# Transformer with banded and causal attention and expert-choice routed experts

A Trainium2 kernel in raw Bass, and a series of changes to it. Each change is traced through the code, then its result is given.

`embed` prepares the input rows, `tower` carries two sequences (streams `s` in `ST`) through banded-attention layers and one causal layer, and `choose` and `experts` select rows per expert and apply the expert networks. In `tower` a half-turn pairs the front `F` of one turn (projections, stacked bf16 queries and keys, first-pass scores and row maxima) with the back `K` of another (second-pass scores, exponentials, value products, feed-forward). Each stream owns four PSUM banks: PE writes them, the scalar and vector engines empty them, Pool computes powers, and the sync queue moves rows and weights. The second pass adds the mask on PE and subtracts the maximum through extra contraction rows, and a column of ones in `vaug` yields the denominator. Order comes from explicit semaphores, in each `Phase` one per key and stream, whose wait values `Phase.value` computes as the turn number times the increments per turn plus an offset.

## The inputs

The reference program's inputs, by name, type and shape:

~~~text
x: int32 [32, 256]
mask_BS_i1_0: int32 [32, 256]
L0_tok_emb_word: float32 [8000, 192]
L0_tok_emb_pos: float32 [1024, 192]
L0_tok_emb_ln_s: float32 [192]
L0_tok_emb_ln_b: float32 [192]
L0_tok_Wq: float32 [4, 192, 192]
L0_tok_bq: float32 [4, 192]
L0_tok_Wk: float32 [4, 192, 192]
L0_tok_bk: float32 [4, 192]
L0_tok_Wv: float32 [4, 192, 192]
L0_tok_bv: float32 [4, 192]
L0_tok_Wo: float32 [4, 192, 192]
L0_tok_bo: float32 [4, 192]
L0_tok_ln1_s: float32 [4, 192]
L0_tok_ln1_b: float32 [4, 192]
L0_tok_W1: float32 [4, 192, 768]
L0_tok_b1: float32 [4, 768]
L0_tok_W2: float32 [4, 768, 192]
L0_tok_b2: float32 [4, 192]
L0_tok_ln2_s: float32 [4, 192]
L0_tok_ln2_b: float32 [4, 192]
L0_attn_W_attn: float32 [192, 576]
L0_attn_b_attn: float32 [576]
L0_attn_W_proj: float32 [192, 192]
L0_attn_b_proj: float32 [192]
L0_ffn_gate_weight: float32 [16, 192]
L0_ffn_Wg: float32 [16, 768, 192]
L0_ffn_Wu: float32 [16, 768, 192]
L0_ffn_Wd: float32 [16, 192, 768]
L0_ffn_Ws_g: float32 [384, 192]
L0_ffn_Ws_u: float32 [384, 192]
L0_ffn_Ws_d: float32 [192, 384]
~~~

## The kernel

This version passes the check below. Parts that the changes do not touch are left out, as marked.

~~~python
import numpy as np
import concourse.bass as bass
from concourse import mybir
from collections import namedtuple
from contextlib import ExitStack
F32 = mybir.dt.float32
BF16 = mybir.dt.bfloat16
I32 = mybir.dt.int32
ALU = mybir.AluOpType
ACT = mybir.ActivationFunctionType
AX = mybir.AxisListType.X
P = 128
D = 192
DC = 96
NH = 12
DH = 16
S = 256
W = 64
T = S // P
FF = 768
FC = FF // P
FS = 384
FSC = FS // P
E = 16
NST = 2
SLOTS = 6
STK = P
XROW = D + E
NEG_BAND = -1.0e30
NEG_KEY = -1.0e30
NEG_START = -3.0e38
M_FLOOR = -4.0e9
SCALE = 0.25
ST = (0, 1)
BAND_COLS = [(0, 0, 192), (192, 64, 192)]
CAUSAL_Q = [(0, 0, 128), (128, 0, 256)]
CAUSAL_K = [(0, 0, 256), (256, 128, 128)]
SCOLS = 384
TOK_FRONT_LINKS = 5
TOK_BACK_LINKS = 10
CAUSAL_FRONT_LINKS = 9
CAUSAL_BACK_LINKS = 6
Turn = namedtuple("Turn", "s it pair wf wb")
Plan = namedtuple("Plan", "input qk proj v h1 up res stats mean center norm")
TOK_PLAN = Plan(input=1, qk=3, proj=2, v=6, h1=8, up=9, res=1, stats=2, mean=2, center=3, norm=4)
CAUSAL_PLAN = Plan(input=0, qk=1, proj=2, v=12, h1=10, up=12, res=2, stats=3, mean=4, center=5, norm=6)
LAG = 2
def constants():
    def cols(ranges, fn):
        m = np.zeros((P, SCOLS), np.float32)
        for t, (c, f0, w) in enumerate(ranges):
            part = (t * P + np.arange(P))[:, None]
            free = (f0 + np.arange(w))[None, :]
            m[:, c:c + w] = fn(part, free)
        return m
    band = lambda a, b: np.where(np.abs(a - b) <= W, 0.0, NEG_BAND)
    masks = np.stack([
        cols(BAND_COLS, band),
        cols(BAND_COLS, band),
        cols(CAUSAL_Q, lambda q, k: np.where(k <= q, 0.0, NEG_BAND)),
        cols(CAUSAL_K, lambda k, q: np.where(k <= q, 0.0, NEG_BAND)),
# ... lines 62 to 88 left out
def wait_apart(eng, sem, value, held, held_value):
    eng.lower_val(value)
    eng.wait_ge(held, held_value)
    eng.wait_ge(sem, value)
class Semaphores:
    def __init__(self, nc):
        self.nc, self.all = nc, []
    def __call__(self, name):
        self.all.append(self.nc.alloc_semaphore(name))
        return self.all[-1]
    def lift(self, sems):
        for s in sems:
            self.nc.sync.sem_inc(s, 1)
        self.nc.all_engine_barrier()
    def close(self):
        self.nc.clear_and_free_semaphores(self.all)
        self.nc.all_engine_barrier()
        self.all = []
class Phase:
    def __init__(self, sems, counts, tag, lifted):
        self.n, self.lifted = counts, lifted
        self.sem = {k: [sems(f"{tag}_{k}{s}") for s in ST] for k in counts}
        sems.lift([x for k in lifted for x in self.sem[k]])
    def value(self, key, it, k=None):
        n = self.n[key]
        return it * n + ((n if k is None else k) + (key in self.lifted))
    def wait(self, eng, key, s, it, k=None):
        assert k != 0 or key in self.lifted, key
        eng.wait_ge(self.sem[key][s], self.value(key, it, k))
    def wait_apart(self, eng, key, s, it, k, held, held_value):
        wait_apart(eng, self.sem[key][s], self.value(key, it, k), held, held_value)
    def inc(self, ins, key, s):
        ins.then_inc(self.sem[key][s], 16 if key in ("h_in", "am_in", "h_st", "x_st", "y_st", "s_st") else 1)
def build(nc, a, out, B, L, V):
    ctx = ExitStack()
    with ctx:
        N = B * S
        NT = N // P
        PAIRS = B // NST
        NIT = L * PAIRS
        CAP = N // E * 2
        hbuf = nc.dram_tensor("hbuf", [(L + 1) * N + NST * S, D], F32, kind="Internal").ap()
        xs = nc.dram_tensor("xs", [N, XROW], F32, kind="Internal").ap()
        sd = nc.dram_tensor("sd", [E, N], F32, kind="Internal").ap()
        am_d = nc.dram_tensor("am_d", [B + NST, S], F32, kind="Internal").ap()
        ids_d = nc.dram_tensor("ids_d", [E, CAP], I32, kind="Internal").ap()
# ... lines 135 to 138 left out
def embed(nc, a, hbuf, am_d, B, V, HROWS):
    N = B * S
    NT = N // P
    G = 4
    STEPS = NT // G
    PAST = 2
    MASK_LINKS = 15
    with ExitStack() as ctx:
        sb = lambda name, shape, dt: ctx.enter_context(nc.sbuf_tensor("emb_" + name, shape, dt))
# ... lines 148 to 162 left out
        PADW = S + 2 * W
# ... lines 164 to 171 left out
        def _(sp):
            sp.dma_start(ids_raw[:], a["x"].rearrange("b (t p) -> p (b t)", p=P), allow_slow_non_contiguous=True).then_inc(in_sem, 16)
            sp.dma_start(pos[:], a["emb_pos"].rearrange("(t p) d -> p t d", p=P)).then_inc(row_sem, 16)
            sp.dma_start(lnw[:], a["emb_ln"].to_broadcast([P, 2 * D])).then_inc(row_sem, 16)
# ... lines 176 to 208 left out
            def link(ins):
                n[0] += 1
                ins.then_inc(chain, 1)
                dve.wait_ge(chain, n[0])
# ... lines 213 to 262 left out
def tower(nc, a, hbuf, am_d, xs, sd, out, B, L):
    N = B * S
    NT = N // P
    PAIRS = B // NST
    NIT = L * PAIRS
    with ExitStack() as ctx:
        sb = lambda name, shape, dt: ctx.enter_context(nc.sbuf_tensor(name, shape, dt))
        sbs = lambda name, shape, dt: [sb(f"{name}{s}", shape, dt) for s in ST]
        sem = Semaphores(nc)
        bank = [[ctx.enter_context(nc.psum_tensor(f"bank{s}{i}", [P, 512], F32)) for i in range(4)] for s in ST]
        wqkv = sb("wqkv", [DC, 2, 3 * D], F32)
        wo = sb("wo", [DC, 2, D], F32)
        w1 = sb("w1", [DC, 2, FF], F32)
        w2 = sb("w2", [P, FC, D], F32)
        vecf = sb("vecf", [P, 4 * D], F32)
        vec = sb("vec", [P, 5 * D], F32)
        b1 = sb("b1", [P, FC], F32)
        BO = 3 * D
        L1S, L1B, B2, L2S, L2B = (i * D for i in range(5))
        wide = lambda at: vec[:, at:at + D].unsqueeze(1).to_broadcast([P, T, D])
        eye = sb("eye", [P, P], F32)
        eyeb = sb("eyeb", [P, P], BF16)
        maskf = sb("maskf", [P, 4, SCOLS], F32)
        maskb = sb("maskb", [P, 4, SCOLS], BF16)
        spare = sb("spare", [P, NH, SCOLS], BF16)
        window = sb("window", [P, T, S], F32)
        rope = sb("rope", [P, T, 3, DH], F32)
        kb_i = sb("kb_i", [P, NT], I32)
        kb = sb("kb", [P, NT + 2 * NST * T], F32)
        amc = sb("amc", [P, NT], F32)
        half = sb("half", [P, T], F32)
        hcur = sbs("hcur", [P, T, D], F32)
        hT = sbs("hT", [DC, 2, S], F32)
        qk = sbs("qk", [P, T, 2, NH, DH], F32)
        rem = sbs("rem", [P, T, 2, NH, DH], F32)
        vaug = sbs("vaug", [P, T, NH, 32], F32)
        stack = sbs("stack", [P, T, 2, NH, STK], BF16)
        qT = sbs("qT", [P, NH, S], BF16)
        kT = sbs("kT", [P, NH, S], BF16)
        mx = sbs("mx", [P, T, NH], F32)
        mrow = sbs("mrow", [P, T, NH, 32], BF16)
        NPT = 4
        pT = sbs("pT", [P, NPT, SCOLS], F32)
        amb = sbs("amb", [P, S], F32)
        wam = sbs("wam", [P, T, S], F32)
        den = sbs("den", [P, T, NH], F32)
        att = sbs("att", [P, T, D], F32)
        resid = sbs("resid", [P, T, D], F32)
        h1 = sbs("h1", [P, T, D], F32)
        hout = sbs("hout", [P, T, D], F32)
        stt = sbs("stt", [P, T, 6], F32)
        mv = sbs("mv", [P, T, 2], F32)
        ve = sbs("ve", [P, T], F32)
        rstd = sbs("rstd", [P, T], F32)
        gw = sb("gw", [DC, 2, E], F32)
        xr = sbs("xr", [P, T, XROW], F32)
        sig = sbs("sig", [P, T, E], F32)
        sT = sbs("sT", [E, S], F32)
        w_front, w_back = sem("w_front"), sem("w_back")
        c_in, c_ok, kb_ok, half_ok = sem("c_in"), sem("c_ok"), sem("kb_ok"), sem("half_ok")
        common = dict(
            h_in=16, hT_ps=1, hT=1, qk_ps=2, v_ps=1, qk=2, v=1, stk=1, fill=6, ev_v=3, ev_s=3,
            sc1=NH, mx=NH, m=1, mT_ps=3, mT=3, sc2=NH, p=NH, pv=NH, ot=1, otT_ps=2, att=1,
            aT_ps=1, aT=1, wo_ps=1, var1=1, rstd1=1, h1=1, h1T_ps=1, h1T=1)
        ctx.callback(sem.close)
# ... lines 328 to 332 left out
        flat_pT = lambda s: pT[s][:].rearrange("p a b -> p (a b)")
        def pe_transposes(src, dst):
            for c in range(2):
                for t in range(T):
                    last = nc.tensor.transpose(dst[0:DC, c * S + t * P:c * S + (t + 1) * P],
                                               src[:, t, c * DC:(c + 1) * DC], eye[:])
            return last
        def pe_qk(ph, pe, F, t):
            s = F.s
            if t == 0:
                ph.wait(pe, "hT", s, F.it)
                if F.wf is not None:
                    pe.wait_ge(w_front, F.wf)
            for c in range(2):
                last = nc.tensor.matmul(bank[s][1 + t][:, 0:2 * D], hT[s][:, c, t * P:(t + 1) * P],
                                        wqkv[:, c, 0:2 * D], start=(c == 0), stop=(c == 1))
            ph.inc(last, "qk_ps", s)
        def pe_v(ph, pe, F):
            s = F.s
            for t in range(T):
                for c in range(2):
                    last = nc.tensor.matmul(bank[s][3][:, t * D:(t + 1) * D], hT[s][:, c, t * P:(t + 1) * P],
                                            wqkv[:, c, 2 * D:3 * D], start=(c == 0), stop=(c == 1))
            ph.inc(last, "v_ps", s)
        def pe_fill(ph, pe, F, f, bank3_key):
# ... lines 358 to 361 left out
                ph.wait(pe, bank3_key, s, F.it, 0)
            if f == 4:
                ph.wait(pe, "ev_v", s, F.it, 1)
            if f == 5:
                ph.wait(pe, "ev_s", s, F.it, 1)
            dst = bank[s][f % 4][:].bitcast(BF16)
            side, h0 = f // 3, (f % 3) * 4
            for j in range(4):
                for t in range(T):
                    last = nc.tensor.transpose(dst[:, j * S + t * P:j * S + (t + 1) * P],
                                               stack[s][:, t, side, h0 + j, :], eyeb[:])
            ph.inc(last, "fill", s)
        def pe_scores1(ph, pe, F, h, qcols):
            s = F.s
            if h == 0:
                ph.wait(pe, "ev_v", s, F.it)
                ph.wait(pe, "ev_s", s, F.it)
            if h >= 3:
                ph.wait(pe, "mx", s, F.it, h - 2)
            dst = bank[s][h % 3]
            for t, (c0, f0, w) in enumerate(qcols):
                last = nc.tensor.matmul(dst[:, c0:c0 + w], qT[s][:, h, t * P:(t + 1) * P],
                                        kT[s][:, h, f0:f0 + w], start=(t == 0), stop=(t == T - 1))
            ph.inc(last, "sc1", s)
        def pe_maxima(ph, pe, F):
            s = F.s
            ph.wait(pe, "m", s, F.it)
            for f in range(3):
                dst = bank[s][f][:].bitcast(BF16)
                for j in range(4):
                    for t in range(T):
                        last = nc.tensor.transpose(dst[DC:P, j * S + t * P:j * S + (t + 1) * P],
                                                   mrow[s][:, t, f * 4 + j, :], eyeb[:], tile_position=(0, DC))
                ph.inc(last, "mT_ps", s)
        def pe_scores2(ph, pe, K, h, masks, kcols):
            s = K.s
            if h == 0:
                ph.wait(pe, "mT", s, K.it)
            if h >= 2:
                ph.wait(pe, "p", s, K.it, h - 1)
            dst = bank[s][h % 2]
            nc.tensor.matmul(dst[:, 0:SCOLS], eyeb[:], maskb[:, masks + 1, :], start=True, stop=False)
            for t, (c0, f0, w) in enumerate(kcols):
                last = nc.tensor.matmul(dst[:, c0:c0 + w], kT[s][:, h, t * P:(t + 1) * P],
                                        qT[s][:, h, f0:f0 + w], start=False, stop=(t == T - 1))
            ph.inc(last, "sc2", s)
        def pe_product(ph, pe, K, h, kcols):
            s = K.s
            if h == 0:
                ph.wait(pe, "v", s, K.it)
            ph.wait(pe, "p", s, K.it, h + 1)
            g, j = h // 4, h % 4
            dst = bank[s][2 + g // 2]
            at = (g % 2) * S
            (_, _, w0), (c1, f1, w1_) = kcols
            parts = [(0, 0, 0, w0), (1, c1, f1, w0 - f1), (1, c1 + w0 - f1, w0, f1 + w1_ - w0)]
            parts = [part for part in parts if part[3]]
            for n, (t, c0, f0, w) in enumerate(parts):
                last = nc.tensor.matmul(dst[32 * j:32 * j + 32, at + f0:at + f0 + w],
                                        vaug[s][:, t, h, :], pT[s][:, h % NPT, c0:c0 + w],
                                        start=(n == 0), stop=(n == len(parts) - 1), tile_position=(0, 32 * j))
            ph.inc(last, "pv", s)
        def pe_unkept(ph, pe, K):
            s = K.s
            ph.wait(pe, "wam", s, K.it)
            for t in range(T):
                for k in range(T):
                    last = nc.tensor.matmul(
                        bank[s][0][:, t * D:(t + 1) * D], wam[s][:, k, t * P:(t + 1) * P],
                        vaug[s][:, k, :, 0:DH], start=(k == 0), stop=(k == T - 1))
            ph.inc(last, "u_ps", s)
        def pe_output(ph, pe, K):
            s = K.s
            oT = qk[s][:].rearrange("p t s h d -> p (t s h d)")
            ph.wait(pe, "ot", s, K.it)
            for t in range(T):
                for g in range(3):
                    last = nc.tensor.transpose(bank[s][1 + t][:, g * P:(g + 1) * P],
                                               oT[:, g * S + t * P:g * S + (t + 1) * P], eye[:])
                ph.inc(last, "otT_ps", s)
        def pe_att_T(ph, pe, K):
            ph.wait(pe, "att", K.s, K.it)
            ph.inc(pe_transposes(att[K.s], bank[K.s][3]), "aT_ps", K.s)
        def pe_project(ph, pe, K):
            s = K.s
            ph.wait(pe, "aT", s, K.it)
            if K.wb is not None:
                pe.wait_ge(w_back, K.wb)
            for t in range(T):
                for c in range(2):
                    last = nc.tensor.matmul(bank[s][1][:, t * D:(t + 1) * D], hT[s][:, c, t * P:(t + 1) * P],
                                            wo[:, c, :], start=(c == 0), stop=(c == 1))
            ph.inc(last, "wo_ps", s)
        def pe_h1_T(ph, pe, K, src):
            ph.wait(pe, "h1", K.s, K.it)
            ph.inc(pe_transposes(src[K.s], bank[K.s][3]), "h1T_ps", K.s)
# ... lines 458 to 467 left out
        def pe_down(ph, pe, K):
            s = K.s
            for t in range(T):
                for f in range(FC):
                    if t == 0 and f in (0, FC - 2, FC - 1):
                        ph.wait(pe, "g", s, K.it, max(FC - 2, f + 1))
                    last = nc.tensor.matmul(bank[s][3][:, t * D:(t + 1) * D],
                                            flat_pT(s)[:, f * S + t * P:f * S + (t + 1) * P], w2[:, f, :],
# ... lines 476 to 507 left out
        def tensor_half(ph, pe, F, K):
            causal = ph is not tok
            qcols, kcols, masks = (CAUSAL_Q, CAUSAL_K, 2) if causal else (BAND_COLS, BAND_COLS, 0)
            plan, up = (CAUSAL_PLAN, pe_shared_up) if causal else (TOK_PLAN, pe_up)
            for h in range(NH + LAG):
                if K and h < NH:
                    pe_scores2(ph, pe, K, h, masks, kcols)
                if F and h == plan.input:
                    if causal:
                        ph.wait(pe, "sT", F.s, F.it, 0)
                    ph.wait(pe, "x0" if causal else "h_in", F.s, F.it)
                    ph.inc(pe_transposes((h1 if causal else hcur)[F.s], bank[F.s][0]), "hT_ps", F.s)
                if F and h in (plan.qk, plan.qk + 1):
                    pe_qk(ph, pe, F, h - plan.qk)
                if K and h >= LAG:
                    pe_product(ph, pe, K, h - LAG, kcols)
            for f in range(6):
                if K and f == 2:
                    pe_output(ph, pe, K)
                if K and not causal and f == 5:
                    pe_unkept(ph, pe, K)
                if F:
                    pe_fill(ph, pe, F, f, "y" if causal else "r2")
            for h in range(NH):
                if K and h == 0:
                    pe_att_T(ph, pe, K)
                if K and h == plan.proj:
                    pe_project(ph, pe, K)
                if F and h == plan.v:
                    pe_v(ph, pe, F)
                if K and h == plan.h1:
                    pe_h1_T(ph, pe, K, xr if causal else h1)
                if K and h >= plan.up:
                    up(ph, pe, K, h - plan.up)
                if F:
                    pe_scores1(ph, pe, F, h, qcols)
            if F and plan.v == NH:
                pe_v(ph, pe, F)
            if K:
                for f in range(NH - plan.up, FSC if causal else FC):
                    up(ph, pe, K, f)
            if F:
                pe_maxima(ph, pe, F)
            if K:
                (pe_shared_down if causal else pe_down)(ph, pe, K)
        def scalar_half(ph, act, F, K):
            causal = ph is not tok
            plan = CAUSAL_PLAN if causal else TOK_PLAN
            for h in range(NH):
                if K:
                    s = K.s
                    ph.wait(act, "sc2", s, K.it, h + 1)
                    if h >= NPT:
                        ph.wait(act, "pv", s, K.it, h - NPT + 1)
                    ph.inc(nc.scalar.activation(pT[s][:, h % NPT, :], bank[s][h % 2][:, 0:SCOLS], ACT.Exp,
                                                scale=SCALE), "p", s)
                if F and h == plan.input:
                    ph.wait(act, "hT_ps", F.s, F.it)
                    ph.inc(nc.scalar.copy(hT[F.s][:], bank[F.s][0][0:DC, :]), "hT", F.s)
            if K:
                oT = qk[K.s][:].rearrange("p t s h d -> p (t s h d)")
                ph.wait(act, "pv", K.s, K.it)
                nc.scalar.copy(oT[:, 0:2 * S], bank[K.s][2][:])
                ph.inc(nc.scalar.copy(oT[:, 2 * S:3 * S], bank[K.s][3][:, 0:S]), "ot", K.s)
# ... lines 572 to 602 left out
            def __init__(self, ph, dve, turn, key):
                self.ph, self.dve, self.key, self.s, self.k = ph, dve, key, turn.s, 0
                self.base = turn.it * ph.n[key]
            def link(self, fn):
                if self.k:
                    self.wait()
                self.inc(fn())
            def inc(self, ins):
                self.k += 1
                ins.then_inc(self.ph.sem[self.key][self.s], 1)
            def wait(self):
                self.dve.wait_ge(self.ph.sem[self.key][self.s], self.base + self.k)
            def wait_apart(self, held, held_value):
                wait_apart(self.dve, self.ph.sem[self.key][self.s], self.base + self.k, held, held_value)
            def end(self):
                assert self.k == self.ph.n[self.key], (self.key, self.k)
        def norm_stats(ch, x):
            nc.vector.bn_stats(stt[ch.s][:, 0, :], x[:, 0, :])
            ch.inc(nc.vector.bn_stats(stt[ch.s][:, 1, :], x[:, 1, :]))
        def norm_mean(ch):
            s = ch.s
            ch.wait_apart(c_ok, 9)
            nc.vector.bn_aggr(mv[s][:, 0, :], stt[s][:, 0, :])
            ch.inc(nc.vector.bn_aggr(mv[s][:, 1, :], stt[s][:, 1, :]))
        def norm_var(ch, key, eps):
            s = ch.s
            ch.wait()
            ch.ph.inc(nc.vector.tensor_scalar(ve[s][:], mv[s][:, :, 1], eps, None, ALU.add), key, s)
        def norm_scale(ch, it, x, dst, key, done=None):
            s = ch.s
            ch.ph.wait(ch.dve, key, s, it)
            for t in range(T):
                last = nc.vector.tensor_scalar(dst[:, t, :], x[:, t, :], mv[s][:, t, 0:1],
                                               rstd[s][:, t:t + 1], ALU.subtract, ALU.mult)
            ch.inc(last) if done is None else ch.ph.inc(last, done, s)
        def norm_center(ch, x, scale):
            s = ch.s
            for t in range(T):
                last = nc.vector.scalar_tensor_tensor(x[:, t, :], x[:, t, :], mv[s][:, t, 0:1], vec[:, scale:scale + D],
                                                      ALU.subtract, ALU.mult)
            ch.inc(last)
        def norm_finish(ch, it, x, key, shift, done):
            s = ch.s
            ch.ph.wait(ch.dve, key, s, it)
            ch.wait()
            for t in range(T):
                last = nc.vector.scalar_tensor_tensor(x[:, t, :], x[:, t, :], rstd[s][:, t:t + 1], vec[:, shift:shift + D],
                                                      ALU.mult, ALU.add)
            ch.ph.inc(last, done, s)
# ... lines 652 to 667 left out
        def rotary(eng, step, s, t):
# ... lines 669 to 673 left out
            step(lambda: eng.tensor_tensor(
                even_odd(rem, 1), even_odd(qk, 0), rope[:, t, 2, 0:8].unsqueeze(1).to_broadcast([P, 2 * NH, 8]),
                ALU.mult))
            step(lambda: eng.tensor_tensor(
                heads(qk), heads(qk), rope[:, t, 0, :].unsqueeze(1).to_broadcast([P, 2 * NH, DH]), ALU.mult))
            step(lambda: eng.tensor_tensor(heads(qk), heads(qk), heads(rem), ALU.add))
        def dve_stack(ph, dve, ch, F, kbcol):
            s = F.s
            flat = lambda x: x[:].rearrange("p t s h d -> p (t s h) d")
            sl = lambda i: stack[s][:].rearrange("p t s h (m d) -> p (t s h) m d", d=DH)[:, :, i, :]
            side = lambda w: stack[s][:, :, w].rearrange("p t h (m d) -> p t h m d", d=DH)
            ph.wait(dve, "qk", s, F.it)
            ch.link(lambda: nc.vector.tensor_copy(sl(0), flat(qk[s])))
# ... lines 687 to 690 left out
            nc.vector.tensor_tensor(side(1)[:, :, :, 4], rem[s][:, :, 1], side(1)[:, :, :, 1], ALU.subtract)
            for w, dst, src in ((0, 2, 0), (0, 4, 0), (0, 3, 1), (1, 3, 0), (1, 5, 0), (1, 2, 1)):
                nc.vector.tensor_copy(side(w)[:, :, :, dst], side(w)[:, :, :, src])
            ph.inc(nc.vector.tensor_copy(stack[s][:, :, 1, :, DC], kbcol.unsqueeze(2).to_broadcast([P, T, NH])),
                   "stk", s)
        def dve_fill(ph, dve, F, f):
            s = F.s
            dst = (qT if f < 3 else kT)[s][:, (f % 3) * 4:(f % 3) * 4 + 4, :]
            ph.wait(dve, "fill", s, F.it, f + 1)
            ph.inc(nc.vector.tensor_copy(dst, bank[s][f % 4][:].bitcast(BF16)), "ev_v", s)
        def dve_row_max(ph, dve, F, h, qcols):
            s = F.s
            ph.wait_apart(dve, "sc1", s, F.it, h + 1, c_ok, 9)
            src = bank[s][h % 3]
            masks = 0 if qcols is BAND_COLS else 2
            for t, (c0, _, w) in enumerate(qcols):
                last = nc.vector.tensor_tensor_reduce(spare[:, h, c0:c0 + w], src[:, c0:c0 + w], maskf[:, masks, c0:c0 + w],
                                                      1.0, NEG_START, ALU.add, ALU.max, mx[s][:, t, h:h + 1])
            ph.inc(last, "mx", s)
        def dve_maxima(ph, dve, ch, F):
            s = F.s
            ph.wait(dve, "mx", s, F.it)
            ch.inc(nc.vector.tensor_scalar(mx[s][:], mx[s][:], M_FLOOR, None, ALU.max))
            ch.link(lambda: nc.vector.tensor_copy(mrow[s][:, :, :, 1], mx[s][:]))
            ch.wait()
            ph.inc(nc.vector.tensor_tensor(mrow[s][:, :, :, 2], mx[s][:], mrow[s][:, :, :, 1], ALU.subtract), "m", s)
            ch.end()
        def dve_maxima_rows(ph, dve, F):
            for f in range(3):
                ph.wait(dve, "mT_ps", F.s, F.it, f + 1)
                ph.inc(nc.vector.tensor_copy(qT[F.s][DC:P, f * 4:f * 4 + 4, :], bank[F.s][f][DC:P, :].bitcast(BF16)),
                       "mT", F.s)
        def o_tokens(s, t):
            return bank[s][1 + t][:, 0:SCOLS].rearrange("p (h d) -> p h d", d=32)
        def dve_sums(ph, dve, ch, K, am):
            s = K.s
            ph.wait(dve, "otT_ps", s, K.it)
            for t in range(T):
                if am is not None:
                    last = nc.vector.tensor_scalar(den[s][:, t], o_tokens(s, t)[:, :, DH], am[:, t:t + 1], None, ALU.add)
                else:
# ... lines 732 to 746 left out
        def dve_add_unkept(ph, dve, ch, K):
            s = K.s
            ch.wait()
            ph.wait(dve, "u_ps", s, K.it)
            ph.inc(nc.vector.tensor_tensor(flat_tok(att[s]), flat_tok(att[s]), bank[s][0][:, 0:2 * D], ALU.add), "att", s)
        def input_norm_begin(ph, dve, turn):
            ch = Chain(ph, dve, turn, "nl")
            ph.wait(dve, "h_in", turn.s, turn.it)
            norm_stats(ch, hcur[turn.s])
            norm_mean(ch)
            norm_var(ch, "var0", 1e-5)
            ch.end()
        def input_norm_end(ph, dve, turn):
            norm_scale(Chain(ph, dve, turn, "nl"), turn.it, hcur[turn.s], h1[turn.s], "rstd0", "x0")
# ... lines 761 to 856 left out
        def input_rstd(ph, pool, s, it):
            ph.wait(pool, "var0", s, it)
            ph.inc(nc.gpsimd.tensor_tensor(rstd[s][:], ve[s][:], half[:], ALU.pow), "rstd0", s)
# ... lines 860 to 904 left out
            half_of(ph, eng, None, Turn(1, last, last, None, None))
        def setup_dve(dve):
            dve.wait_ge(c_in, 16 * 6)
            nc.vector.tensor_copy(eyeb[:], eye[:]).then_inc(c_ok, 1)
            nc.vector.tensor_copy(maskb[:], maskf[:]).then_inc(c_ok, 1)
            nc.vector.memset(kb[:, NT:], 0.0).then_inc(c_ok, 1)
            nc.vector.tensor_scalar(kb[:, 0:NT], kb_i[:], 0, -NEG_KEY, ALU.is_gt, ALU.mult).then_inc(kb_ok, 1)
            dve.wait_ge(kb_ok, 1)
            nc.vector.tensor_scalar(kb[:, 0:NT], kb[:, 0:NT], NEG_KEY, None, ALU.add).then_inc(c_ok, 1)
            for s in ST:
                nc.vector.memset(vaug[s][:], 0.0)
                nc.vector.memset(mrow[s][:], 0.0)
                nc.vector.memset(stack[s][:, :, :, :, DC:], 0.0).then_inc(kb_ok, 1)
            dve.wait_ge(kb_ok, 3)
            for s in ST:
                nc.vector.memset(vaug[s][:, :, :, DH:DH + 1], 1.0)
                nc.vector.memset(mrow[s][:, :, :, 0:1], 1.0)
                nc.vector.memset(stack[s][:, :, 0, :, DC:DC + 1], 1.0)
                nc.vector.memset(stack[s][:, :, 1, :, DC + 1:DC + 3], -1.0).then_inc(c_ok, 1)
            nc.vector.memset(ve[0][:], 1.0).then_inc(c_ok, 1)
            nc.vector.memset(ve[1][:], 1.0).then_inc(c_ok, 1)
            nc.vector.memset(rstd[0][:], 1.0).then_inc(c_ok, 1)
            dve.wait_ge(c_ok, 9)
        with nc.Block() as block:
            @block.sync
            def _(sp):
                sp.dma_start(eye[:], a["c_eye"]).then_inc(c_in, 16)
                sp.dma_start(maskf[:], a["c_masks"].rearrange("m p c -> p m c")).then_inc(c_in, 16)
                sp.dma_start(window[:], a["c_window"]).then_inc(c_in, 16)
                sp.dma_start(rope[:], a["c_rope"]).then_inc(c_in, 16)
                sp.dma_start(kb_i[:], a["mask"].rearrange("b (t p) -> p (b t)", p=P), allow_slow_non_contiguous=True).then_inc(c_in, 16)
                sp.dma_start(amc[:], am_d[0:B, :].rearrange("b (t p) -> p (b t)", p=P), allow_slow_non_contiguous=True).then_inc(c_in, 16)
                def load_h(it_in, s):
                    rows = hbuf[bass.ds(it_in * (NST * S) + s * S, S), :]
                    tok.inc(sp.dma_start(hcur[s][:], rows.rearrange("(t p) d -> p t d", p=P)), "h_in", s)
                def load_am(pair, s):
                    tok.inc(sp.dma_start(amb[s][:], am_d[bass.ds(pair * NST + s, 1), :].to_broadcast([P, S])), "am_in", s)
                def loads(F):
                    s = F.s
                    tok.wait_apart(sp, "hb", s, F.it, 1, c_in, 96)
                    tok.wait(sp, "hT_ps", s, F.it)
                    tok.wait_apart(sp, "h_st", s, F.it, 0, c_in, 96)
                    load_h(F.it + 1, s)
                    tok.wait_apart(sp, "wam", s, F.it, None, c_in, 96)
                    load_am(F.pair + 1, s)
                def store(K):
                    s = K.s
                    tok.wait_apart(sp, "h2", s, K.it, None, c_in, 96)
                    rows = hbuf[bass.ds((K.it + PAIRS) * (NST * S) + s * S, S), :]
                    tok.inc(sp.dma_start(rows.rearrange("(t p) d -> p t d", p=P), hout[s][:]), "h_st", s)
                def load_front(l):
                    sp.dma_start(wqkv[:], a["wqkv"][bass.ds(l, 1)].rearrange("o p c n -> (o p) c n")).then_inc(w_front, 16)
                    sp.dma_start(vecf[:], a["vec"][bass.ds(l, 1), 0:4 * D].to_broadcast([P, 4 * D])).then_inc(w_front, 16)
                def load_back(l):
                    for dst, key in ((wo, "wo"), (w1, "w1"), (w2, "w2")):
                        sp.dma_start(dst[:], a[key][bass.ds(l, 1)].rearrange("o p c n -> (o p) c n")).then_inc(w_back, 16)
                    sp.dma_start(vec[:], a["vec"][bass.ds(l, 1), 4 * D:9 * D].to_broadcast([P, 5 * D])).then_inc(w_back, 16)
                    sp.dma_start(b1[:], a["b1"][bass.ds(l, 1)].rearrange("o p n -> (o p) n")).then_inc(w_back, 16)
                load_front(0)
                for s in ST:
                    load_h(0, s)
                    load_am(0, s)
                load_back(0)
                loads(Turn(0, 0, 0, None, None))
                with sp.Fori(0, L) as l:
                    with sp.Fori(0, PAIRS - 1) as i:
                        it = l * PAIRS + i
                        loads(Turn(1, it, i, None, None))
                        store(Turn(0, it, i, None, None))
                        loads(Turn(0, it + 1, i + 1, None, None))
                        store(Turn(1, it, i, None, None))
# ... lines 976 to 991 left out
            def _(pool):
                nc.gpsimd.memset(half[:], -0.5).then_inc(half_ok, 1)
                pool.wait_ge(half_ok, 1)
                pool.wait_ge(c_ok, 9)
                token_layers(pool, pool_half)
            @block.scalar
            def _(act):
                token_layers(act, scalar_half)
            @block.vector
            def _(dve):
                setup_dve(dve)
                token_layers(dve, vector_half)
            @block.tensor
            def _(pe):
                pe.wait_ge(c_ok, 9)
                token_layers(pe, tensor_half)
        layer_sems.close()
# ... lines 1009 to 1013 left out
        with nc.Block() as block:
            @block.sync
            def _(sp):
                sp.dma_start(gw[:], a["gw"]).then_inc(c_in, 16)
                def load_h(i, s):
                    rows = hbuf[bass.ds(i * (NST * S) + (L * N + s * S), S), :]
                    car.inc(sp.dma_start(hcur[s][:], rows.rearrange("(t p) d -> p t d", p=P)), "h_in", s)
                def sync_half(ph, sp, F, K):
# ... lines 1022 to 1026 left out
                    if K:
# ... lines 1028 to 1030 left out
                        ph.inc(sp.dma_start(xs[rows, :].rearrange("(t p) d -> p t d", p=P), xr[s][:]), "x_st", s)
                        ph.wait_apart(sp, "sT", s, K.it, None, c_in, 16 * 7)
                        ph.inc(sp.dma_start(sd[:, rows], sT[s][:]), "s_st", s)
                        ph.wait(sp, "y", s, K.it)
# ... lines 1035 to 1042 left out
            def _(pool):
                for s in ST:
                    input_rstd(car, pool, s, 0)
                causal_layer(pool, pool_half, car)
            @block.scalar
            def _(act):
                act.wait_ge(c_in, 16 * 7)
                causal_layer(act, scalar_half, car)
            @block.vector
            def _(dve):
                dve.wait_ge(c_in, 16 * 7)
                for s in ST:
                    input_norm_begin(car, dve, Turn(s, 0, 0, None, None))
                    input_norm_end(car, dve, Turn(s, 0, 0, None, None))
                causal_layer(dve, vector_half, car)
            @block.tensor
            def _(pe):
                pe.wait_ge(c_in, 16 * 7)
                causal_layer(pe, tensor_half, car)
def choose(nc, a, sd, ids_d, N, CAP):
    SEG = P // E
    LEN = N // SEG
    NBLK = LEN // P
    NTILE = SEG * NBLK
    HI = CAP // 32
    with ExitStack() as ctx:
        sb = lambda name, shape, dt: ctx.enter_context(nc.sbuf_tensor("sel_" + name, shape, dt))
# ... lines 1070 to 1098 left out
        ps_cnt = ctx.enter_context(nc.psum_tensor("ps_cnt", [P, 512], F32))
        ps_tr = [ctx.enter_context(nc.psum_tensor(f"ps_tr{u}", [P, 512], F32)) for u in range(2)]
        ps_id = [ctx.enter_context(nc.psum_tensor(f"ps_id{u}", [P, 512], F32)) for u in range(2)]
# ... lines 1102 to 1126 left out
        def _(dve):
# ... lines 1128 to 1133 left out
            with dve.Fori(0, 30) as k:
# ... lines 1135 to 1143 left out
                nc.vector.scalar_tensor_tensor(out=thr[:], in0=cand[:], scalar=flag[:], in1=thr[:],
                                               op0=ALU.mult, op1=ALU.max).then_inc(thr_ok, 1)
            dve.wait_ge(thr_ok, 31)
            n = [0]
            def link(ins):
                n[0] += 1
                ins.then_inc(chain, 1)
                dve.wait_ge(chain, n[0])
# ... lines 1152 to 1172 left out
            for w in range(2):
                for c in range(NBLK // 4 if NBLK >= 4 else 1):
# ... lines 1175 to 1177 left out
                    nc.vector.tensor_copy(hlT[:, w, c * 4:c * 4 + nb, :].rearrange("p c r -> p (c r)"),
                                          ps_tr[k % 2][:, 0:nb * P]).then_inc(hlT_ok, 1)
            dve.wait_ge(hlT_ok, 2 * max(NBLK // 4, 1))
            def tables(i):
                for u in range(2):
# ... lines 1183 to 1217 left out
        def _(pool):
            with pool.Fori(0, E // 2) as i:
                pool.wait_ge(oc[0], i + 1)
                nc.gpsimd.tensor_tensor(oh_lo[0][:, :, 1, :], oh_lo[0][:, :, 0, :],
                                        tileb[:].unsqueeze(2).to_broadcast([P, NTILE, 32]), ALU.mult).then_inc(by_tile, 1)
        @block.tensor
        def _(pe):
            pe.wait_ge(tab_in, 16 * 8)
            with pe.Fori(0, 30) as k:
                pe.wait_ge(cnt_ok, k + 1)
                nc.tensor.matmul(ps_cnt[:, 0:1], same[:], cnt[:], start=True, stop=True).then_inc(tot_ok, 1)
            pe.wait_ge(blk_in, 1)
            pe.wait_ge(chain, 2)
            pe.wait_ge(thr_ok, 31)
            nc.tensor.matmul(ps_cnt[:, 0:1], same[:], cnts[:, 0:1], start=True, stop=True)
            nc.tensor.matmul(ps_cnt[:, 1:2], before[:], cnts[:, 1:2], start=True, stop=True).then_inc(blk_out, 1)
            pe.wait_ge(blk_in, 2)
            nc.tensor.matmul(ps_cnt[:, 2:3], before[:], cnts[:, 3:4], start=True, stop=True).then_inc(blk_out, 1)
            pe.wait_ge(hl_ok, 1)
            nf = max(NBLK // 4, 1)
# ... lines 1238 to 1257 left out
def experts(nc, a, xs, ids_d, out, N, CAP):
    G = CAP // P
    HALF = 512
    NHALF = CAP // HALF
    y_out = out.rearrange("b s d -> (b s) d")
    U = (0, 1)
    with ExitStack() as ctx:
        sb = lambda name, shape, dt: ctx.enter_context(nc.sbuf_tensor("exp_" + name, shape, dt))
# ... lines 1266 to 1276 left out
        ps_x = [ctx.enter_context(nc.psum_tensor(f"ps_x{i}", [P, 512], F32)) for i in range(2)]
        ps_g = [ctx.enter_context(nc.psum_tensor(f"ps_g{i}", [P, 512], F32)) for i in range(2)]
        ps_u = [ctx.enter_context(nc.psum_tensor(f"ps_u{i}", [P, 512], F32)) for i in range(2)]
        ps_y = [ctx.enter_context(nc.psum_tensor(f"ps_y{i}", [P, 512], F32)) for i in range(2)]
# ... lines 1281 to 1287 left out
        NX = G // 2
        NF = NHALF * FC
# ... lines 1290 to 1295 left out
            def load(e, u):
                one = bass.ds(e, 1)
                sp.dma_start(idx[u][:], ids_d[one, :].rearrange("o (p g) -> (o p) g", g=G)).then_inc(i_in[u], 16)
                for dst, key in ((wg, "ewg"), (wu, "ewu"), (wd, "ewd")):
                    sp.dma_start(dst[u][:], a[key][one].rearrange("o p c n -> (o p) c n")).then_inc(w_in[u], 16)
# ... lines 1301 to 1309 left out
            def gather(i, u):
                wait_apart(pool, i_in[u], i * 16 + 16, eye_in, 16)
                for g in range(G):
                    pool.indirect_dma_start(xg[u][:, g, :], None, xs,
                                            bass.IndirectOffsetOnAxis(ap=idx[u][:, g:g + 1], axis=0)
                                            ).then_inc(g_in[u], 16)
# ... lines 1316 to 1336 left out
        def _(act):
            def read_xT(e):
                for k in range(1, NX, 2):
                    act.wait_ge(xT_ps, e * NX + k + 1)
                    nc.scalar.copy(xT[:, :, k * 2 * P:(k + 1) * 2 * P], ps_x[k % 2][0:DC, :].rearrange("p (c n) -> p c n", c=2)
                                   ).then_inc(xT_s, 1)
            def gates(e):
                for k in range(NF):
                    act.wait_ge(gu_ps, e * NF + k + 1)
                    act.wait_ge(hid_ok, e * NF + max(k, 1))
                    nc.scalar.activation(sg[k % 2][:], ps_g[k % 2][:], ACT.Silu).then_inc(sg_ok, 1)
            read_xT(0)
# ... lines 1349 to 1356 left out
        def _(dve):
            def read_xT(e):
                for k in range(0, NX, 2):
                    dve.wait_ge(xT_ps, e * NX + k + 1)
                    nc.vector.tensor_copy(xT[:, :, k * 2 * P:(k + 1) * 2 * P],
                                          ps_x[k % 2][0:DC, :].rearrange("p (c n) -> p c n", c=2)).then_inc(xT_v, 1)
            def hidden(e):
                for k in range(NF):
                    dve.wait_ge(sg_ok, e * NF + k + 1)
                    nc.vector.tensor_tensor(hid[:, k // FC, k % FC, :], sg[k % 2][:], ps_u[k % 2][:], ALU.mult
                                            ).then_inc(hid_ok, 1)
# ... lines 1368 to 1387 left out
        def _(pe):
# ... lines 1389 to 1399 left out
            def gate_up(i, u):
# ... lines 1401 to 1404 left out
                for k in range(NF):
                    n0, f = (k // FC) * HALF, k % FC
                    pe.wait_ge(hid_ok, e * NF + max(k, 1))
                    for w, dst in ((wg, ps_g), (wu, ps_u)):
                        for c in range(2):
# ... lines 1410 to 1412 left out
            def down(i, u):
                e = i * 2 + u
                pe.wait_ge(hid_ok, e * NF + (NF + 1))
                for k in range(NX):
                    pe.wait_ge(y_ok, e * NX + max(k, 1))
                    for j in range(2):
                        g = 2 * k + j
# ... lines 1420 to 1439 left out
def kernel(**inputs):
# ... lines 1441 to 1444 left out
    B = g["x"].shape[0]
    L = tok["Wq"].shape[0]
    V = tok["emb_word"].shape[0]
# ... lines 1448 to 1470 left out
    for name, v in arrays.items():
        v = np.ascontiguousarray(v)
        feed[f"in_{name}"] = v
        aps[name] = nc.dram_tensor(f"in_{name}", list(v.shape), mybir.dt.from_np(v.dtype), kind="ExternalInput").ap()
    out = nc.dram_tensor("out", [B, S, D], F32, kind="ExternalOutput").ap()
# ... lines 1476 to 1479 left out
~~~

## The check

Each version is built for the chip and then run in the instruction-level simulator with its race detector on. The run must end, and the outputs must be finite and agree with the reference within bounds. A version can fail by a data race (a PSUM bank conflict among them), a semaphore race, a deadlock, NaN or inf, wrong values, a read of memory that it has not written, or a refusal by the build. The simulator fills memory that was never written with NaN and refuses most reads of bytes that still belong to an earlier tile.

## Change 1, to the kernel above

~~~diff
--- before.py
+++ after.py
@@ -284,7 +284,7 @@
         eyeb = sb("eyeb", [P, P], BF16)
         maskf = sb("maskf", [P, 4, SCOLS], F32)
         maskb = sb("maskb", [P, 4, SCOLS], BF16)
-        spare = sb("spare", [P, NH, SCOLS], BF16)
+        spare = sb("spare", [P, T, S], F32)
         window = sb("window", [P, T, S], F32)
         rope = sb("rope", [P, T, 3, DH], F32)
         kb_i = sb("kb_i", [P, NT], I32)
@@ -704,7 +704,7 @@
             src = bank[s][h % 3]
             masks = 0 if qcols is BAND_COLS else 2
             for t, (c0, _, w) in enumerate(qcols):
-                last = nc.vector.tensor_tensor_reduce(spare[:, h, c0:c0 + w], src[:, c0:c0 + w], maskf[:, masks, c0:c0 + w],
+                last = nc.vector.tensor_tensor_reduce(spare[:, t, 0:w], src[:, c0:c0 + w], maskf[:, masks, c0:c0 + w],
                                                       1.0, NEG_START, ALU.add, ALU.max, mx[s][:, t, h:h + 1])
             ph.inc(last, "mx", s)
         def dve_maxima(ph, dve, ch, F):
~~~

The change reshapes `spare` from bf16 `[P, NH, SCOLS]` to fp32 `[P, T, S]` and makes `dve_row_max` index its discarded elementwise output by `t` instead of by head. Two things are to be checked: whether successive heads' writes to the same `spare` bytes are ordered as the race detector requires, and whether `spare[:, t, 0:w]` holds every width in `BAND_COLS` and `CAUSAL_Q`.

For `h = 0` and `h = 1` the `t = 0` reduction on DVE now writes the same bytes, `spare[:, 0, 0:192]`. Between the two, `dve_row_max` waits only for `c_ok` at 9, which `setup_dve` has already reached, and for `sc1` at `h + 1`. PE raises `sc1`, and `pe_scores1` waits for `mx` only under `if h >= 3`. Head 1's scores go to bank 1 and need nothing from head 0's reduction.

So `sc1` can stand at 2 while head 0's reduction is still writing. That reduction's completion shows only in `mx`, for which DVE waits later, in `dve_maxima`. Head 1's first write to `spare` is therefore unordered against head 0's, and the race detector rejects it. On a chip `mx` would be unharmed, because it comes from `src` and `maskf` alone.

The widths are 192 and 192 in `BAND_COLS`, 128 and 256 in `CAUSAL_Q`. Each row of `spare` holds `S` = 256 elements and there are `T` = 2 rows, so every slice fits. The shape is right; the missing order decides.

Verdict: it fails with a data race.

Result: the version failed with a data race.

~~~text
RaceCondition: Single-core race (core 0)
WRITE(spare) without proper synchronization with prior op WRITE(spare) which is DVE instruction #352, but this WRITE is only synchronized with DVE instructions through #351.
Prior Instruction I-1627 : DVE TENSOR_TENSOR_REDUCE_ADD_MAX wait:S[t_sc10]>=1 out=[dt.float32@spare_set:[[512, 128], [1, 192]], dt.float32@mx0_set:[[24, 128], [1, 1]]] in=[dt.float32@bank00_set:[[512, 128], [1, 192]], dt.float32@maskf_set:[[1536, 128], [1, 192]], -300000000000000000000000000000000000000, 1] isa_opcode=174 verify=True op_name=TENSOR_TENSOR_REDUCE_ADD_MAX rd1_en=True subdim=0 shape=CustomDveShape.TTSS imm2=0.0 row=1 perf_max=0 stateful=False 
[cut]
~~~

## Change 2, to the kernel above

~~~diff
--- before.py
+++ after.py
@@ -704,7 +704,7 @@
             src = bank[s][h % 3]
             masks = 0 if qcols is BAND_COLS else 2
             for t, (c0, _, w) in enumerate(qcols):
-                last = nc.vector.tensor_tensor_reduce(spare[:, h, c0:c0 + w], src[:, c0:c0 + w], maskf[:, masks, c0:c0 + w],
+                last = nc.vector.tensor_tensor_reduce(spare[:, t, 0:w], src[:, c0:c0 + w], maskf[:, masks, c0:c0 + w],
                                                       1.0, NEG_START, ALU.add, ALU.max, mx[s][:, t, h:h + 1])
             ph.inc(last, "mx", s)
         def dve_maxima(ph, dve, ch, F):
~~~

The change keeps the shape of `spare` but makes `dve_row_max` write its elementwise output to `spare[:, t, 0:w]` for every head instead of `spare[:, h, c0:c0 + w]`. Two things are to be checked: whether every element of `mx` depends on nothing kept in `spare`, and whether repeated writes to the same `spare` bytes by successive heads are ordered as the race detector requires.

Each `tensor_tensor_reduce` reads `src[:, c0:c0 + w]` from the score bank and `maskf[:, masks, c0:c0 + w]`, starts from `NEG_START`, and puts its maximum in `mx[s][:, t, h:h + 1]`. `spare` appears only as the elementwise output, and its row of `SCOLS` = 384 holds widths up to 256. No element of `mx` depends on what `spare` keeps, so a chip would compute the same maxima whichever write landed last.

Indexing by `t` sends all twelve heads to two rows. Head 0 and head 1 both write `spare[:, 0, 0:192]` for `t = 0`. Head 1 is preceded by waits for `sc1` at 2 and `c_ok` at 9. `c_ok` was complete after `setup_dve`, and `sc1` counts PE's matmuls, which wait for `mx` only from `h >= 3` on.

Nothing in that chain reports that head 0's reduction has finished; its `mx` increment is awaited by DVE only in `dve_maxima`. Two writes to the same bytes stand without a semaphore between them, which is a data race under the detector's rule.

Verdict: it fails with a data race.

Result: the version failed with a data race.

~~~text
RaceCondition: Single-core race (core 0)
WRITE(spare) without proper synchronization with prior op WRITE(spare) which is DVE instruction #352, but this WRITE is only synchronized with DVE instructions through #351.
Prior Instruction I-1627 : DVE TENSOR_TENSOR_REDUCE_ADD_MAX wait:S[t_sc10]>=1 out=[dt.bfloat16@spare_set:[[4608, 128], [1, 192]], dt.float32@mx0_set:[[24, 128], [1, 1]]] in=[dt.float32@bank00_set:[[512, 128], [1, 192]], dt.float32@maskf_set:[[1536, 128], [1, 192]], -300000000000000000000000000000000000000, 1] isa_opcode=174 verify=True op_name=TENSOR_TENSOR_REDUCE_ADD_MAX rd1_en=True subdim=0 shape=CustomDveShape.TTSS imm2=0.0 row=1 perf_max=0 stateful=False 
[cut]
~~~

## Change 3, to the kernel above

~~~diff
--- before.py
+++ after.py
@@ -700,12 +700,14 @@
             ph.inc(nc.vector.tensor_copy(dst, bank[s][f % 4][:].bitcast(BF16)), "ev_v", s)
         def dve_row_max(ph, dve, F, h, qcols):
             s = F.s
-            ph.wait_apart(dve, "sc1", s, F.it, h + 1, c_ok, 9)
+            ph.wait(dve, "sc1", s, F.it, h + 1)
             src = bank[s][h % 3]
-            masks = 0 if qcols is BAND_COLS else 2
-            for t, (c0, _, w) in enumerate(qcols):
-                last = nc.vector.tensor_tensor_reduce(spare[:, h, c0:c0 + w], src[:, c0:c0 + w], maskf[:, masks, c0:c0 + w],
-                                                      1.0, NEG_START, ALU.add, ALU.max, mx[s][:, t, h:h + 1])
+            if qcols is BAND_COLS:
+                last = nc.vector.tensor_reduce(mx[s][:, :, h], src[:, 0:SCOLS].rearrange("p (t k) -> p t k", t=T),
+                                               AX, ALU.max)
+            else:
+                for t, (c0, _, w) in enumerate(qcols):
+                    last = nc.vector.tensor_reduce(mx[s][:, t, h:h + 1], src[:, c0:c0 + w], AX, ALU.max)
             ph.inc(last, "mx", s)
         def dve_maxima(ph, dve, ch, F):
             s = F.s
~~~

The change makes `dve_row_max` take `tensor_reduce` maxima straight from the score bank, without adding `maskf`, writing `spare` or waiting on `c_ok`. Two things are to be checked: whether a maximum in `mx` that includes scores outside the mask still leaves the normalised attention within bounds, and whether the `"p (t k) -> p t k"` view matches `BAND_COLS` and the layout of `mx[s][:, :, h]`.

`pe_scores1` writes unmasked scores, so the maximum m can exceed the in-mask one. `pe_scores2` still adds `maskb[:, masks + 1, :]`, so keys outside the mask give exponential zero. Each row subtracts one m through `mrow`, and the factor exp(-`SCALE` * m) enters the value columns and the ones column `DH` of `vaug` alike, so it cancels in the quotient. In the token layers `dve_sums` also adds `am`, without that factor. The kernel above already shifts by a data-dependent m, so `am` fits a softmax only if it is zero in every row that keeps a key; in a row that keeps none, every exponential is zero whatever m is. A larger m cannot overflow. A key with the bias -1e30 in column `DC` cannot raise it. An fp32 exponential leaves the normal range near -87, a raw gap of 348 at `SCALE` 0.25; with projection weights of ordinary size, 16-term dot products of projected layer-normalised rows stay well inside that.

`BAND_COLS` starts at 0 and 192 with width 192, so `(t k)` over 384 columns splits exactly there, and PE writes all 384. `mx[s][:, :, h]` takes the two results in order of `t`. The unequal causal widths 128 and 256 use the `else` branch. `mx` still rises once per head, and `setup_dve` already ends with `dve.wait_ge(c_ok, 9)`, so every order is kept.

Verdict: it passes the check.

Result: the version passed the check.

## Change 4, to the kernel above

~~~diff
--- before.py
+++ after.py
@@ -417,10 +417,12 @@
             parts = [(0, 0, 0, w0), (1, c1, f1, w0 - f1), (1, c1 + w0 - f1, w0, f1 + w1_ - w0)]
             parts = [part for part in parts if part[3]]
             for n, (t, c0, f0, w) in enumerate(parts):
-                last = nc.tensor.matmul(dst[32 * j:32 * j + 32, at + f0:at + f0 + w],
-                                        vaug[s][:, t, h, :], pT[s][:, h % NPT, c0:c0 + w],
-                                        start=(n == 0), stop=(n == len(parts) - 1), tile_position=(0, 32 * j))
-            ph.inc(last, "pv", s)
+                for j in range(4):
+                    last = nc.tensor.matmul(dst[32 * j:32 * j + 32, at + f0:at + f0 + w],
+                                            vaug[s][:, t, 4 * g + j, :], pT[s][:, (4 * g + j) % NPT, c0:c0 + w],
+                                            start=(n == 0), stop=(n == len(parts) - 1), tile_position=(0, 32 * j))
+                    if n == len(parts) - 1:
+                        ph.inc(last, "pv", s)
         def pe_unkept(ph, pe, K):
             s = K.s
             ph.wait(pe, "wam", s, K.it)
~~~

The change makes each call of `pe_product` loop over the four heads of group `g`, issuing their matmuls and a `pv` increment for each, while the per-head calls and waits stay as they were. Two things are to be checked: whether the wait on `p` for `h + 1` covers every `pT` slot the call reads, and whether `pv` rises by exactly `NH` per turn.

`pe_product` for `h = 0` waits for `p` at 1, which the scalar engine raises when head 0's exponentials are in slot 0 of `pT[s]`. The new inner loop then reads slots `(4 * g + j) % NPT`, which are 0, 1, 2 and 3. PE's other wait on `p` by then is in `pe_scores2` for `h = 2`, with value `h - 1`, again 1. Thus `j = 0` is covered, while `j = 1` reads slot 1 with no wait for `p` at 2.

The activation for head 1 may still be writing that slot, so this is a data race at the second matmul of the first call. A chip is harmed too: slot 3 needs `pe_scores2` for `h = 3`, which PE issues after this call, so its contents cannot be head 3's.

`pv` rises four times in each of twelve calls, 48 per turn, while `pv=NH` counts 12. The scalar engine's waits for slot reuse and for `ot` would pass early. That is a second fault, but the first `pv` increment comes with the last of the three parts, after the read of slot 1.

Verdict: it fails with a data race.

Result: the version failed with a data race.

~~~text
RaceCondition: Single-core race (core 0)
READ(pT0) without proper synchronization with prior op WRITE(pT0) which is Activation instruction #6, but this READ is only synchronized with Activation instructions through #5.
Prior Instruction I-1213 : ACT Activation wait:S[t_sc20]>=R[Activation_tmp_1210] out=[dt.float32@pT0_set+384:[[1536, 128], [1, 384]]] in=[dt.float32@bank01_set:[[512, 128], [1, 384]], 0, 0.25, 0] func=ActivationFunctionType.Exp  update:S[t_p0]++1
Current Instruction I-2806 :  PE Matmult out=[dt.float32@bank02_set+16384:[[512, 32], [1, 192]]] in=[dt.float32@pT0_set+384:[[1536, 128], [1, 192]], dt.float32@vaug0_set+32:[[768, 128], [1, 32]]] start_tensor_calc=True stop_tensor_calc=False tile_size=(128, 32) tile_position=(0, 32) 
~~~
